# A change to a kernel

A Trainium2 kernel in raw Bass. Each change is traced through the code before it is run; then its result is given, and at the end why.

## The inputs

The reference program's inputs, by name, type and shape:

~~~text
x: float32 [6250, 128]
src: int32 [200000]
dst: int32 [200000]
L0_gnn_W1: float32 [256, 128]
L0_gnn_b1: float32 [128]
L0_gnn_W2: float32 [128, 1]
L0_gnn_b2: float32 [1]
L0_gnn_Wl: float32 [128, 128]
L0_gnn_bl: float32 [128]
L1_gnn_W1: float32 [128, 128]
L1_gnn_b1: float32 [128]
L1_gnn_R1: float32 [128, 128]
L1_gnn_W2: float32 [128, 128]
L1_gnn_b2: float32 [128]
L1_gnn_R2: float32 [128, 128]
~~~

## The kernel

This version passes the check below. Parts that the changes do not touch are left out, as marked.

~~~python
import numpy as np
from contextlib import ExitStack
import concourse.bass as bass
from concourse import mybir
from concourse.alu_op_type import AluOpType as ALU
F32 = mybir.dt.float32
BF16 = mybir.dt.bfloat16
I32 = mybir.dt.int32
U8 = mybir.dt.uint8
I16 = mybir.dt.int16
F8 = mybir.dt.float8e4
ACT = mybir.ActivationFunctionType
# ... lines 13 to 17 left out
TILES = -(-NODES // P)
# ... lines 19 to 60 left out
CAP_BY_RANK = ((25, 16, 15, 14) + (13,) * 2 + (12,) * 3 + (11,) * 4 + (10,) * 5 + (9,) * 6 + (8,) * 6 + (7,) * 5
# ... lines 62 to 65 left out
CAP = tuple(CAP_BY_RANK[rank_of_place(u)] for u in range(TILES))
CAP_ALL = sum(CAP)
FIRST = tuple(sum(CAP[0:u]) for u in range(TILES))
HOT_CAP = (11, 9, 8, 8, 7, 7, 7)
HOTS = RANGES
CAP_LEFT = tuple(HOT_CAP[u // RANGE] if u % RANGE == 0 else CAP[u] for u in range(TILES))
WCOLS = RCOLS + P
assert WCOLS == 2 * BANK and len(HOT_CAP) == HOTS and all(CAP_LEFT[u] <= CAP[u] for u in range(TILES))
TINY = 1e-30
assert max(CAP) <= NEAR
# ... lines 76 to 90 left out
def gnn(nc, x_in, src_in, dst_in, w1_in, b1_in, w2_in, b2_in, wl_in, bl_in,
# ... lines 92 to 109 left out
    with ExitStack() as whole:
# ... lines 111 to 684 left out
        with ExitStack() as ctx:
# ... lines 686 to 772 left out
            def _(dve):
# ... lines 774 to 847 left out
                for u in range(TILES):
                    own.did(dve.memset(cap[:, u:u + 1], float(CAP[u])))
# ... lines 850 to 899 left out
        with ExitStack() as ctx:
            sb, ps, sem = tensors(ctx)
            at = sb("l_at", [P, 1])
# ... lines 903 to 922 left out
            def _(dve):
                def body(t, blocks, before):
                    base = t * 2 + before * 6 + 1
                    dve.wait_ge(v_did, base)
                    dve.tensor_copy(at[:, :], row_info[:, bass.ds(t, 1), 0]).then_inc(v_did, 1)
                    dve.tensor_copy(left[:, :], row_info[:, bass.ds(t, 1), 1]).then_inc(v_did, 1)
                    with dve.Fori(0, blocks) as b:
# ... lines 930 to 932 left out
                        dve.tensor_scalar(where[:, :], at[:, :], float(EDGES_PAD - BLOCK), None,
                                          ALU.min).then_inc(v_did, 1)
                        dve.wait_ge(v_did, done + 1)
                        dve.sem_inc(where_made, 1)
                        dve.tensor_scalar(at[:, :], at[:, :], float(BLOCK), None, ALU.add).then_inc(v_did, 1)
                        dve.tensor_scalar(valid[:, :], iota_block[:, :], left[:, :], None,
                                          ALU.is_lt).then_inc(v_did, 1)
                        dve.wait_ge(v_did, done + 3)
                        dve.tensor_scalar(left[:, :], left[:, :], float(-BLOCK), None,
                                          ALU.add).then_inc(v_did, 1)
                        dve.wait_ge(block_fetched, n * 16 + 16)
                        dve.scalar_tensor_tensor(shifted[:, :], fetched[:, :], float(-ZERO_ROW), valid[:, :],
                                                 ALU.add, ALU.mult).then_inc(v_did, 1)
                        dve.wait_ge(v_did, done + 5)
                        dve.wait_ge(block_written, n * 32 + 1)
                        dve.tensor_scalar(laid[:, :], shifted[:, :], float(ZERO_ROW), None,
                                          ALU.add).then_inc(v_did, 1)
                        dve.wait_ge(v_did, done + 6)
                        dve.sem_inc(block_laid, 1)
                with is_slow(dve):
                    dve.sem_inc(v_did, 1)
                    dve.sem_inc(block_laid, 1)
                    tile_loop(dve, body)
            @block.gpsimd
            def _(pool):
                def body(t, blocks, before):
                    with pool.Fori(0, blocks) as b:
                        n = before + b
                        pool.wait_ge(where_made, n + 1)
                        pool.wait_ge(block_laid, n + 1)
                        turn(pool, turns)
                        pool.indirect_dma_start(fetched[:, :], None, nbrs,
                                                bass.IndirectOffsetOnAxis(where[:, 0:1], 0)
                                                ).then_inc(block_fetched, 16)
                with is_slow(pool):
                    tile_loop(pool, body)
            @block.sync
            def _(sp):
                def body(t, blocks, before):
                    first = tile_value(sp, G_OFF, t, SLOTS_MAX // GROUP - BLOCK // GROUP)
                    with sp.Fori(0, blocks) as b:
                        n = before + b
                        sp.wait_ge(block_written, n * 32 + 1)
                        turn(sp, turns)
                        sp.wait_ge(block_laid, n + 2)
                        at_group = nc.s_assert_within(
                            first + b * (BLOCK // GROUP), 0, (SLOTS_MAX - BLOCK) // GROUP,
                            skip_runtime_bounds_check_because="SLOTS_MAX bounds all tiles' slots")
                        sp.dma_start(slots[:, bass.ds(at_group * GROUP, BLOCK)],
                                     laid[:, :]).then_inc(block_written, 16)
                        sp.dma_start(slot_tile[:, bass.ds(at_group, BLOCK // GROUP)],
                                     tile_ids[0:1, bass.ds(t, 1), :].squeeze(1)).then_inc(block_written, 16)
                with is_slow(sp):
                    sp.sem_inc(block_written, 1)
                    tile_loop(sp, body)
                    total = tile_value(sp, B_OFF, LTILES - 1, BLOCKS_MAX)
                    sp.wait_ge(block_written, total * 32 + 33)
                    turn(sp, turns)
        SELECTS = RANGES * TILES
        CHUNK = RANGE
        CHUNKS_OF = TILES // CHUNK
        AT_END = SELECTS
        def allowed_at(caps, g, ahead):
            return g * SELECTS // sum(caps) - ahead
        def ring_places(caps, tiles, ring, flows):
            places, recent, at = [], [], 0
            for n in range(tiles):
                size = caps[n % TILES]
                if at + size > ring:
                    at = 0
                under = [m for m, first, end in recent if first < at + size and at < end]
                recent = [r for r in recent if not (r[1] < at + size and at < r[2])] + [(n, at, at + size)]
                places.append((at, max(under + [n - flows]) + 1))
                at += size
            return places
        def landed_counts(caps, tiles, flows):
            sums, counts = [0] * flows, []
            for n in range(tiles):
                sums[n % flows] += 16 * caps[n % TILES]
                counts.append(sums[n % flows])
            return counts
# ... lines 1014 to 1023 stand in the diff
        FOURS = TILES // COLS * COLS
        MASK_AT = ((1, 4, 6), (3, 7, 9))
        whole_mask = ExitStack()
        mask_r = whole_mask.enter_context(nc.sbuf_tensor("mask_r", [P, TILES, TILES], F32))
        with nc.cleanup_on_exit(), ExitStack() as ctx:
            sb, ps, _ = tensors(ctx)
            sem = nc.alloc_semaphore
            own_b = sb("a_own_b", [P, TILES + 1, D])
            minus_bt = sb("a_minus_bt", [P, NODES_PAD])
            source = [sb(f"a_source{e}", [P, CHUNK, D]) for e in range(2)]
            parts = sb("a_parts", [P, TILES, 3, D], BF16)
            pick_row = [sb(f"a_pick_row{e}", [P, WCOLS], BF16) for e in range(A_PICKS)]
            choice = [sb(f"a_choice{e}", [P, CHUNK, WCOLS], F8) for e in range(3)]
            hidden = [sb(f"a_hidden{e}", [P, RCOLS]) for e in range(A_HIDDEN)]
            mask_t = sb("a_mask_t", [P, RCOLS])
            ring = sb("a_ring", [P, A_RING, D])
            value = sb("a_value", [P, CAP_ALL])
            same = sb("a_same", [P, CAP_ALL + 1])
            inner = sb("a_inner", [P, CAP_ALL])
            run = sb("a_run", [P, CAP_ALL])
            to_node = sb("a_to_node", [P, CAP_ALL])
            spare = sb("a_spare", [P, CAP_ALL])
            cell = sb("a_cell", [P, CAP_ALL], I32)
            row_at = sb("a_row_at", [P, TILES], I32)
            far_rows = sb("a_far_rows", [P, GROUP, D])
            far_slots = sb("a_far_slots", [P, GROUP], I32)
            far_tile = sb("a_far_tile", [1, 1], I32)
            far_logit = sb("a_far_logit", [P, GROUP])
            far_value = sb("a_far_value", [P, GROUP])
            far_cell = sb("a_far_cell", [P, GROUP], I32)
            w2_col = sb("a_w2_col", [P, 2 * WIDTH - 1])
            minus_w2 = sb("a_minus_w2", [P, P])
            w2_row = sb("a_w2_row", [P, D])
            b2 = sb("a_b2", [P, 1])
            wide = [ps(f"a_wide{q}", [P, 2 * BANK]) for q in range(2)]
            logits = ps("a_logits", [P, 2 * BANK])
            turned = ps("a_turned", [P, HEAD, D])
            mask_turned = ps("a_mask_turned", [P, HEAD, P])
            w2_clear = sem("a_w2_clear")
            own_loaded = [sem(f"a_own_loaded{a}") for a in range(RANGES)]
            own_turned = sem("a_own_turned")
            bt_made = sem("a_bt_made")
            source_loaded = [sem(f"a_source_loaded{e}") for e in range(2)]
            rest_made = sem("a_rest_made")
            parts_made = sem("a_parts_made")
            pick_loaded = [sem(f"a_pick_loaded{e}") for e in range(A_PICKS)]
            choice_made = sem("a_choice_made")
            choice_stored = [sem(f"a_choice_stored{e}") for e in range(3)]
            selected = sem("a_selected")
            taken = sem("a_taken")
            dotted = sem("a_dotted")
            masks_made = sem("a_masks_made")
            masks_turned = sem("a_masks_turned")
            masks_copied = sem("a_masks_copied")
            landed = [sem(f"a_landed{f}") for f in range(A_FLOWS)]
            rows_did = sem("a_rows_did")
            cells_did = sem("a_cells_did")
            logit_made = sem("a_logit_made")
            weight_made = sem("a_weight_made")
            value_made = sem("a_value_made")
            cells_stored = sem("a_cells_stored")
            slots_laid = sem("a_slots_laid")
            far_loaded = sem("a_far_loaded")
            far_gathered = [sem(f"a_far_gathered{e}") for e in range(2)]
            far_used = sem("a_far_used")
            far_did = sem("a_far_did")
            far_logits_made = sem("a_far_logits_made")
            far_weighed = sem("a_far_weighed")
            far_valued = sem("a_far_valued")
            far_added = [sem(f"a_far_added{e}") for e in range(2)]
            block = ctx.enter_context(nc.Block())
            @block.sync
            def _(sp):
                def load_source(c):
                    if c >= 2:
                        sp.wait_ge(parts_made, 3 * (c - 1))
                    sp.dma_start(source[c % 2][:, :, :],
                                 table_a[c * RCOLS:(c + 1) * RCOLS, :].rearrange("(t p) f -> p t f", p=P)
                                 ).then_inc(source_loaded[c % 2], 16)
                def store_choice(m):
                    a, c, e = m // CHUNKS_OF, m % CHUNKS_OF, m % 3
                    sp.wait_ge(choice_made, CHUNK * (m + 1))
                    sp.dma_start(chosen[a, :, c * CHUNK:(c + 1) * CHUNK, :],
                                 choice[e][:, :, :].bitcast(U8)).then_inc(choice_stored[e], 16)
                def lay_slots(t):
                    if t:
                        sp.wait_ge(slots_laid, 32 * t)
                    first = sp.value_load(tile_info[0:1, QUICK_OFF + t:QUICK_OFF + t + 1], min_val=0,
                                          max_val=SPARE_GROUP)
                    sp.dma_start(slots[:, bass.ds(first * GROUP, NEAR - CAP[t])], near[:, t, CAP[t]:NEAR]
                                 ).then_inc(slots_laid, 16)
                    sp.dma_start(slot_tile[:, bass.ds(first, BLOCK // GROUP)], tile_ids[0:1, t, :]
                                 ).then_inc(slots_laid, 16)
                def lay_left(i):
                    sp.wait_ge(slots_laid, 32 * (TILES + i))
                    first = sp.value_load(tile_info[0:1, HOT_OFF + i:HOT_OFF + i + 1], min_val=0,
                                          max_val=SPARE_GROUP)
                    sp.dma_start(slots[:, bass.ds(first * GROUP, NEAR - HOT_CAP[i])],
                                 near_left[:, i, HOT_CAP[i]:NEAR]).then_inc(slots_laid, 16)
                    sp.dma_start(slot_tile[:, bass.ds(first, BLOCK // GROUP)], tile_ids[0:1, i * RANGE, :]
                                 ).then_inc(slots_laid, 16)
                def load_own(a):
                    sp.dma_start(own_b[:, a * RANGE:(a + 1) * RANGE, :], rows_by_rank[a, :, :, OWN_B_AT:OWN_H_AT]
                                 ).then_inc(own_loaded[a], 16)
                load_source(0)
                load_own(0)
                load_source(1)
                for a in range(1, RANGES):
                    load_own(a)
                sp.wait_ge(w2_clear, 1)
                sp.dma_start(w2_col[:, WIDTH - 1:WIDTH], w2_in).then_inc(w_loaded, 16)
                sp.dma_start(w2_row[:, :], bc(w2_in.rearrange("k o -> o k"), [P, D])).then_inc(w_loaded, 16)
                sp.dma_start(b2[:, :], bc(b2_in.rearrange("(o n) -> o n", o=1), [P, 1])).then_inc(w_loaded, 16)
                for m in range(RANGES * CHUNKS_OF):
                    if m + 2 < CHUNKS_OF:
                        load_source(m + 2)
                    store_choice(m)
                    if m < TILES:
                        lay_slots(m)
                for i in range(HOTS):
                    lay_left(i)
                bodies = bodies_of(sp)
                sp.wait_ge(slots_laid, 32 * (TILES + HOTS))
                with sp.Fori(0, bodies) as j:
                    sp.wait_ge(far_used, j + 1)
                    turn(sp, turns)
                    sp.dma_start(far_slots[:, :], slots[:, bass.ds(j * GROUP, GROUP)]).then_inc(far_loaded, 16)
                    sp.dma_start(far_tile[:, :], slot_tile[:, bass.ds(j, 1)]).then_inc(far_loaded, 16)
                for e in range(3):
                    sp.wait_ge(choice_stored[e], len(range(e, RANGES * CHUNKS_OF, 3)) * 16)
            @block.gpsimd
            def _(pool):
                def gather_tile(u):
                    at, after = A_PLACES[u]
                    if after > 0:
                        pool.wait_ge(logit_made, after)
                    for j in range(CAP[u]):
                        g = FIRST[u] + j
                        if g >= A_RING and g % 2 == 0:
                            pool.wait_ge(taken, allowed_at(CAP, g, 0))
                        pool.indirect_dma_start(ring[:, at + j, :], None, table_a,
                                                bass.IndirectOffsetOnAxis(near[:, u, j:j + 1], 0)
                                                ).then_inc(landed[u % A_FLOWS], 16)
                def store_tile(u):
                    pool.wait_ge(value_made, u + 1)
                    for j in range(FIRST[u], FIRST[u] + CAP[u]):
                        pool.indirect_dma_start(mask_cells, bass.IndirectOffsetOnAxis(cell[:, j:j + 1], 0),
                                                value[:, j:j + 1], None).then_inc(cells_stored, 16)
                for u in range(TILES + A_BEHIND):
                    if u < TILES:
                        gather_tile(u)
                    if u >= A_BEHIND:
                        store_tile(u - A_BEHIND)
                bodies = bodies_of(pool)
                pool.sem_inc(far_used, 1)
                with pool.Fori(0, bodies) as j:
                    pool.wait_ge(far_loaded, j * 32 + 32)
                    turn(pool, turns)
                    for s in range(GROUP):
                        pool.indirect_dma_start(far_rows[:, s, :], None, table_a,
                                                bass.IndirectOffsetOnAxis(far_slots[:, s:s + 1], 0)
                                                ).then_inc(far_gathered[s % 2], 16)
                    pool.wait_ge(far_valued, j + 1)
                    pool.wait_ge(cells_stored, CAP_ALL * 16)
                    turn(pool, turns)
                    for s in range(GROUP):
                        pool.indirect_dma_start(mask_cells, bass.IndirectOffsetOnAxis(far_cell[:, s:s + 1], 0),
                                                far_value[:, s:s + 1], None, compute_op=ALU.add
                                                ).then_inc(far_added[s % 2], 16)
                        pool.wait_ge(far_added[s % 2], j * 32 + (16 + s // 2 * 16))
                        turn(pool, turns)
                    pool.sem_inc(far_used, 1)
            @block.scalar
            def _(act):
                def load_pick(n):
                    a, s, e = n // TILES, n % TILES, n % A_PICKS
                    if n >= A_PICKS:
                        act.wait_ge(choice_made, n - A_PICKS + 1)
                    act.dma_start(pick_row[e][:, :], bc(picks[s:s + 1, a * WCOLS:(a + 1) * WCOLS], [P, WCOLS])
                                  ).then_inc(pick_loaded[e], 16)
                def convert(c, m):
                    if m == 0:
                        act.wait_ge(source_loaded[c % 2], (c // 2 + 1) * 16)
                    else:
                        act.wait_ge(rest_made, 2 * c + m)
                    act.copy(parts[:, c * CHUNK:(c + 1) * CHUNK, m, :], source[c % 2][:, :, :]).then_inc(parts_made, 1)
                def negate_own(a, h, first, count):
                    u = a * RANGE + first
                    act.wait_ge(own_turned, 2 * a + h + 1)
                    act.mul(minus_bt[:, u * P:(u + count) * P], turned[:, 0:count, :].rearrange("p c m -> p (c m)"),
                            -1.0).then_inc(bt_made, 1)
                def make_masks(a):
                    act.wait_ge(dotted, (a + 1) * TILES)
                    if a:
                        act.wait_ge(masks_turned, 2 * a)
                    act.activation(mask_t[:, :], logits[:, 0:RCOLS], ACT.Sigmoid, bias=b2[:, :]).then_inc(masks_made, 1)
                def weigh_tile(u):
                    mine = slice(FIRST[u], FIRST[u] + CAP[u])
                    act.wait_ge(logit_made, u + 1)
                    act.activation(value[:, mine], value[:, mine], ACT.Sigmoid, bias=b2[:, :]
                                   ).then_inc(weight_made, 1)
                for n in range(A_PICKS):
                    load_pick(n)
                for half in HALVES:
                    negate_own(0, *half)
                for m in range(3):
                    convert(0, m)
                act.wait_ge(w_loaded, (3 + 3) * 16)
                for n in range(SELECTS):
                    a, s = n // TILES, n % TILES
                    c, m = s // CHUNK + 1, s % CHUNK
                    if a == 0 and c < CHUNKS_OF and m in (0, 2, 4):
                        convert(c, m // 2)
                    if n + A_PICKS < SELECTS:
                        load_pick(n + A_PICKS)
                    if a < RANGES - 1 and s in TURN_AT:
                        negate_own(a + 1, *HALVES[TURN_AT.index(s)])
                    if a and s == 2:
                        make_masks(a - 1)
                    for u in range(TILES):
                        if n == WEIGHED_AT[u] + 1:
                            weigh_tile(u)
                for u in range(TILES):
                    if WEIGHED_AT[u] + 1 >= SELECTS:
# ... lines 1248 to 1256 left out
            def _(pe):
# ... lines 1258 to 1264 left out
                def select(n):
                    a, s, q, e = n // TILES, n % TILES, n % 2, n // CHUNK % 3
                    if a == 0 and s % CHUNK == 0:
                        pe.wait_ge(parts_made, 3 * (s // CHUNK + 1))
                    pe.wait_ge(choice_made, n + 1)
                    if n >= 2:
                        pe.wait_ge(taken, n - 1)
                    for part in range(3):
                        for lo_c, hi_c in ((0, BANK), (BANK, RCOLS)):
                            last = pe.matmul(wide[q][:, lo_c:hi_c], parts[:, s, part, :],
                                             choice[e][:, s % CHUNK, lo_c:hi_c], start=(part == 0),
# ... lines 1276 to 1284 left out
                def dot(a, first, count):
                    pe.wait_ge(taken, a * TILES + first + count)
# ... lines 1287 to 1307 left out
                for n in range(SELECTS):
# ... lines 1309 to 1318 left out
                    for half, at in zip(HALVES, MASK_AT):
                        if a and s == at[1]:
# ... lines 1321 to 1325 left out
            def _(dve):
                rows = Count(dve, rows_did)
                cells = Count(dve, cells_did)
                def split(c, m):
                    dve.wait_ge(parts_made, 3 * c + m + 1)
                    dve.tensor_tensor(source[c % 2][:, :, :], source[c % 2][:, :, :],
                                      parts[:, c * CHUNK:(c + 1) * CHUNK, m, :], ALU.subtract).then_inc(rest_made, 1)
                def compare(n):
                    m, s = n // CHUNK, n % CHUNK
                    dve.wait_ge(pick_loaded[n % A_PICKS], (n // A_PICKS + 1) * 16)
                    if s == 0 and m >= 3:
                        dve.wait_ge(selected, CHUNK * (m - 2))
                        dve.wait_ge(choice_stored[m % 3], m // 3 * 16)
                    dve.tensor_scalar(choice[m % 3][:, s, :], pick_row[n % A_PICKS][:, :], one_up[:, :], None,
                                      ALU.is_equal, saturate=False).then_inc(choice_made, 1)
                def take(n):
                    a, s = n // TILES, n % TILES
                    dve.wait_ge(selected, n + 1)
                    if s == 0:
                        dve.wait_ge(bt_made, 2 * a + 2)
                    if n >= A_HIDDEN:
                        dve.wait_ge(dotted, n - A_HIDDEN + 1)
                    dve.tensor_tensor(hidden[n % A_HIDDEN][:, :], wide[n % 2][:, 0:RCOLS],
                                      minus_bt[:, a * RCOLS:(a + 1) * RCOLS], ALU.max).then_inc(taken, 1)
                def copy_masks(a, h, first, count):
                    u = a * RANGE + first
                    dve.wait_ge(masks_turned, 2 * a + h + 1)
                    by_four = mask_turned[:, 0:count, :].rearrange("p c (g r) -> p c r g", r=WIDTH)
                    for g in range(COLS):
                        dve.tensor_scalar(mask_r[:, u:u + count, 0:FOURS].rearrange("p c (r g) -> p c r g", g=COLS)[:, :, :, g],
                                          by_four[:, :, 0:FOURS // COLS, g], TINY, None, ALU.max)
                    dve.tensor_scalar(mask_r[:, u:u + count, FOURS:TILES], mask_turned[:, 0:count, FOURS // COLS:FOURS // COLS + 1],
                                      TINY, None, ALU.max).then_inc(masks_copied, 1)
                def find_cells():
                    cells.did(dve.memset(inner[:, :], 1.0))
                    cells.did(dve.memset(same[:, :], 0.0))
                    cells.did(dve.tensor_scalar(row_at[:, :], node_i[:, :], PITCH_BITS, None,
                                                ALU.logical_shift_left))
                    for u in range(TILES):
                        mine = slice(FIRST[u], FIRST[u] + CAP[u])
                        cells.did(dve.tensor_copy(to_node[:, mine], near[:, u, 0:CAP[u]]))
                        cells.did(dve.tensor_scalar(spare[:, mine], iota_block[:, 0:CAP[u]], float(ZERO_ROW + 1), None,
                                                    ALU.add))
                    cells.wait()
                    for u in range(TILES):
                        cells.did(dve.memset(inner[:, FIRST[u] + CAP[u] - 1:FIRST[u] + CAP[u]], 0.0))
                    cells.wait()
                    cells.did(dve.tensor_tensor(same[:, 1:CAP_ALL], to_node[:, 0:CAP_ALL - 1], to_node[:, 1:CAP_ALL],
                                                ALU.is_equal))
                    cells.wait()
                    cells.did(dve.tensor_tensor(same[:, 1:CAP_ALL + 1], same[:, 1:CAP_ALL + 1], inner[:, :], ALU.mult))
                    cells.wait()
                    cells.did(dve.tensor_tensor_scan(run[:, :], same[:, 0:CAP_ALL], bc(ones[:, 0:1], [P, CAP_ALL]),
                                                     0.0, ALU.mult, ALU.add))
                    cells.did(dve.tensor_scalar(inner[:, :], same[:, 1:CAP_ALL + 1], -1.0, 1.0, ALU.mult, ALU.add))
                    cells.did(dve.tensor_tensor(to_node[:, :], to_node[:, :], spare[:, :], ALU.subtract))
                    cells.wait()
                    cells.did(dve.scalar_tensor_tensor(to_node[:, :], to_node[:, :], fast[:, :], inner[:, :], ALU.mult,
                                                       ALU.mult))
                    cells.wait()
                    cells.did(dve.tensor_tensor(cell[:, :], to_node[:, :], spare[:, :], ALU.add))
                    cells.wait()
                    for u in range(TILES):
                        mine = slice(FIRST[u], FIRST[u] + CAP[u])
                        cells.did(dve.tensor_tensor(cell[:, mine], cell[:, mine],
                                                    bc(row_at[:, u:u + 1], [P, CAP[u]]), ALU.bitwise_or))
                    cells.wait()
                def weigh_tile(u):
                    at, size = A_PLACES[u][0], CAP[u]
                    full, mine = [P, size, D], ring[:, at:at + size, :]
                    dve.wait_ge(landed[u % A_FLOWS], A_LANDED[u])
                    if u % RANGE == 0:
                        dve.wait_ge(own_loaded[u // RANGE], 16)
                    rows.did(dve.tensor_tensor(mine, mine, bc(own_b[:, u:u + 1, :], full), ALU.add))
                    rows.wait()
                    rows.did(dve.scalar_tensor_tensor(mine, mine, 0.0, bc(w2_row[:, :].unsqueeze(1), full),
                                                      ALU.max, ALU.mult))
                    rows.wait()
                    dve.tensor_reduce(value[:, FIRST[u]:FIRST[u] + size], mine, AX.X, ALU.add).then_inc(logit_made, 1)
                def value_tile(u):
                    mine = slice(FIRST[u], FIRST[u] + CAP[u])
                    dve.wait_ge(weight_made, u + 1)
                    dve.scalar_tensor_tensor(value[:, mine], value[:, mine], TINY, run[:, mine], ALU.max, ALU.mult
                                             ).then_inc(value_made, 1)
                dve.memset(w2_col[:, :], 0.0).then_inc(w2_clear, 1)
                split(0, 0)
                for n in range(3):
                    compare(n)
                split(0, 1)
                dve.wait_ge(w_loaded, (3 + 3) * 16)
                dve.tensor_scalar(minus_w2[:, :], bc(w2_col[:, WIDTH - 1:WIDTH], [P, P]), -1.0, None, ALU.mult
                                  ).then_inc(w2_clear, 1)
                for n in range(SELECTS):
                    a, s = n // TILES, n % TILES
                    if n + 3 < SELECTS:
                        compare(n + 3)
                    take(n)
# ... lines 1423 to 1429 stand in the diff
                            copy_masks(a - 1, *half)
                    for u in range(TILES):
                        if n == WEIGHED_AT[u]:
                            weigh_tile(u)
                        if n == VALUED_AT[u]:
                            value_tile(u)
                for u in range(TILES):
                    if WEIGHED_AT[u] == AT_END:
                        weigh_tile(u)
                for u in range(TILES):
                    if VALUED_AT[u] == AT_END:
                        value_tile(u)
                for half in HALVES:
                    copy_masks(RANGES - 1, *half)
                bodies = bodies_of(dve)
                dve.sem_inc(far_did, 1)
                with dve.Fori(0, bodies) as j:
                    did = j * 4 + 1
                    dve.wait_ge(far_loaded, j * 32 + 32)
                    turn(dve, turns)
                    tile = dve.value_load(far_tile[0:1, 0:1], min_val=0, max_val=TILES - 1)
                    for e in range(2):
                        dve.wait_ge(far_gathered[e], j * 32 + 32)
                    dve.wait_ge(far_did, did)
                    full = [P, GROUP, D]
                    dve.tensor_tensor(far_rows[:, :, :], far_rows[:, :, :], bc(own_b[:, bass.ds(tile, 1), :], full),
                                      ALU.add).then_inc(far_did, 1)
                    dve.tensor_tensor(far_cell[:, :], far_slots[:, :],
                                      bc(row_at[:, bass.ds(tile, 1)], [P, GROUP]), ALU.bitwise_or
                                      ).then_inc(far_did, 1)
                    dve.wait_ge(far_did, did + 2)
                    turn(dve, turns)
                    dve.scalar_tensor_tensor(far_rows[:, :, :], far_rows[:, :, :], 0.0,
                                             bc(w2_row[:, :].unsqueeze(1), full), ALU.max, ALU.mult
                                             ).then_inc(far_did, 1)
                    dve.wait_ge(far_did, did + 3)
                    turn(dve, turns)
                    dve.tensor_reduce(far_logit[:, :], far_rows[:, :, :], AX.X, ALU.add).then_inc(far_did, 1)
                    dve.wait_ge(far_did, did + 4)
                    dve.sem_inc(far_logits_made, 1)
                    dve.wait_ge(far_weighed, j + 1)
                    turn(dve, turns)
                    dve.tensor_scalar(far_value[:, :], far_value[:, :], TINY, None, ALU.max).then_inc(far_valued, 1)
        BLOCKS = SELECTS
        M_RING = 8
        SCALED = 6
        AHEAD = 4
        FIN_AT = (3, 5, 8, 14)
        ROWS_AT = 24
        ROWS_STORED = 16 * RANGE
        PILED = tuple(u for u in range(TILES) if u % 3 != 2)
        STRAIGHT = tuple(u for u in range(TILES) if u not in PILED)
        def piled_by(k):
            return k // TILES * len(PILED) + sum(u <= k % TILES for u in PILED)
        with ExitStack() as ctx:
            sb, ps, sem = tensors(ctx)
            h_row = sb("b_h_row", [P, TILES, D])
            pick_f = sb("b_pick_f", [P, TILES, TILES])
            onehot = [sb(f"b_onehot{e}", [P, SCALED, P], BF16) for e in range(3)]
            mass = [sb(f"b_mass{e}", [P, RANGE, P]) for e in range(M_RING)]
            flat = [mass[e][:, :, :].rearrange("p c m -> p (c m)") for e in range(M_RING)]
            pile = [sb(f"b_pile{e}", [P, RCOLS]) for e in range(2)]
            h_t = [sb(f"b_h_t{e}", [P, RCOLS]) for e in range(2)]
            xh = [sb(f"b_xh{e}", [P, RANGE, 2 * D]) for e in range(2)]
            x = [xh[e][:, :, 0:D] for e in range(2)]
            h1 = [xh[e][:, :, D:2 * D] for e in range(2)]
            per_mask = sb("b_per_mask", [P, RCOLS])
            half = sb("b_half", [P, RCOLS])
            emb_t = sb("b_emb_t", [P, RCOLS])
            wl = sb("b_wl", [P, D])
            bl = sb("b_bl", [1, D])
            stats = sb("b_stats", [P, RANGE, 6])
            mean = sb("b_mean", [P, RANGE])
            spread = sb("b_spread", [P, RANGE])
            rstd = sb("b_rstd", [P, RANGE])
            agg = [ps(f"b_agg{e}", [P, 2 * BANK]) for e in range(2)]
            totals = [ps(f"b_totals{e}", [P, 2 * BANK]) for e in range(2)]
            product = [agg[e][:, :].rearrange("p (c m) -> p c m", m=D) for e in range(2)]
            rows_loaded = [sem(f"b_rows_loaded{a}") for a in range(RANGES)]
            mass_loaded = [sem(f"b_mass_loaded{e}") for e in range(M_RING)]
# ... lines 1510 to 1747 left out
        LEFT_FIRST = tuple(sum(CAP_LEFT[0:u]) for u in range(TILES))
# ... lines 1749 to 1755 left out
        PLACES, LANDED = (ring_places(CAP_LEFT, LAYERS * TILES, RING, FLOWS),
                          landed_counts(CAP_LEFT, LAYERS * TILES, FLOWS))
        REDUCED_AT = tuple(reduced_at(CAP_LEFT, u, LAG) for u in range(TILES))
        def halved_sizes(size):
# ... lines 1760 to 1763 left out
            return tuple(sizes)
        HALVED = tuple(halved_sizes(CAP_LEFT[u]) for u in range(TILES))
        def halved_at():
            places, end = [], 0
            for u in range(TILES):
# ... lines 1769 to 1772 left out
                places.append(tuple(n if n < SELECTS - 1 else AT_END for n in mine))
            return tuple(places)
        HALVED_AT = halved_at()
        STAGED_AT = tuple(HALVED_AT[a * RANGE + RANGE - 1][-1] for a in range(RANGES))
        assert all(at + 4 * STEP < (a + 1) * TILES + OWN_AT[0] for a, at in enumerate(STAGED_AT[0:RANGES - 1]))
        assert REDUCED_AT[FAR_TILES - 1] <= FAR_AT < STAGED_AT[0]
        assert sum(CAP_LEFT[0:FAR_TILES]) <= RING and REDUCED_AT[RANGES * RANGE - TAIL - 1] <= AT_END
        assert all(at + 5 * STEP < SELECTS for at in STAGED_AT[0:RANGES - 1]) and STAGED_AT[RANGES - 1] == AT_END
        with ExitStack() as ctx:
# ... lines 1782 to 1791 left out
            source = [sb(f"c_source{e}", [P, CHUNK, D]) for e in range(2)]
            parts = sb("c_parts", [P, TILES, 3, D], BF16)
            choice = [sb(f"c_choice{e}", [P, CHUNK, WCOLS], F8) for e in range(3)]
# ... lines 1795 to 1817 left out
            taken = sem("c_taken")
# ... lines 1819 to 1845 left out
            def _(sp):
# ... lines 1847 to 1851 left out
                def load_choice(n):
                    a, c, e = n // CHUNKS_OF % RANGES, n % CHUNKS_OF, n % 3
                    if n >= 3:
                        sp.wait_ge(selected, CHUNK * (n - 2))
                    sp.dma_start(choice[e][:, :, :].bitcast(U8),
                                 chosen[a, :, c * CHUNK:(c + 1) * CHUNK, :]).then_inc(choice_loaded[e], 16)
# ... lines 1858 to 1863 left out
                def load_source(layer, c):
# ... lines 1865 to 1867 left out
                    sp.dma_start(source[i % 2][:, :, :],
                                 table1[layer % 2][c * CHUNK * P:(c + 1) * CHUNK * P, :].rearrange(
# ... lines 1870 to 1902 left out
            def _(pool):
                def node_of(u):
                    return bass.IndirectOffsetOnAxis(row_info[:, u, 2:3], 0)
                def gather_tile(layer, u):
                    n = layer * TILES + u
                    at, after = PLACES[n]
# ... lines 1909 to 1911 left out
                    for j in range(CAP_LEFT[u]):
                        g = LEFT_FIRST[u] + j
                        if g >= FREE and g % 2 == 0:
                            pool.wait_ge(taken, layer * SELECTS + allowed_at(CAP_LEFT, g, AHEAD_BY))
                        pool.indirect_dma_start(ring[:, at + j, :], None, table1[layer % 2],
# ... lines 1917 to 1954 left out
            def _(act):
                def convert(layer, c, m):
# ... lines 1957 to 1961 left out
                    act.copy(parts[:, c * CHUNK:(c + 1) * CHUNK, m, :], source[i % 2][:, :, :]).then_inc(parts_made, 1)
# ... lines 1963 to 1983 left out
                for layer in range(LAYERS):
                    for m in range(3):
                        convert(layer, 0, m)
                    for n in range(TILES):
                        c, m = n // CHUNK + 1, n % CHUNK
# ... lines 1989 to 2006 left out
            def _(pe):
# ... lines 2008 to 2016 left out
                def select(layer, n):
                    a, s = n // TILES, n % TILES
                    no, m = layer * SELECTS + n, (layer * SELECTS + n) // CHUNK
                    q, e = no % 3, m % 3
                    if a == 0 and s % CHUNK == 0:
                        pe.wait_ge(parts_made, 3 * (layer * CHUNKS_OF + s // CHUNK + 1))
                    if s % CHUNK == 0:
                        pe.wait_ge(choice_loaded[e], (m // 3 + 1) * 16)
                    if no >= 3:
                        pe.wait_ge(taken, no - 2)
                    for part in range(3):
                        for lo_c, hi_c in ((0, BANK), (BANK, WCOLS)):
                            last = pe.matmul(wide[q][:, lo_c:hi_c], parts[:, s, part, :],
                                             choice[e][:, s % CHUNK, lo_c:hi_c], start=(part == 0),
# ... lines 2031 to 2068 left out
                for layer in range(LAYERS):
                    for n in range(SELECTS):
# ... lines 2071 to 2089 left out
            def _(dve):
                def split(layer, c, m):
                    i = layer * CHUNKS_OF + c
                    dve.wait_ge(parts_made, 3 * i + m + 1)
                    dve.tensor_tensor(source[i % 2][:, :, :], source[i % 2][:, :, :],
                                      parts[:, c * CHUNK:(c + 1) * CHUNK, m, :], ALU.subtract).then_inc(rest_made, 1)
                def take(layer, n):
                    no, s = layer * SELECTS + n, n % TILES
                    side, found = (even, odd)[s % 2], wide[no % 3][:, 0:WCOLS]
                    dve.wait_ge(selected, no + 1)
                    if s < 2:
                        if s == 0 and no:
                            dve.wait_ge(merged, no // TILES)
                        dve.tensor_copy(side[:, :], found).then_inc(taken, 1)
                    else:
                        dve.wait_ge(taken, no - 1)
                        dve.tensor_tensor(side[:, :], side[:, :], found, ALU.max).then_inc(taken, 1)
                def merge(layer, a):
                    no = range_no(layer, a)
                    dve.wait_ge(taken, (no + 1) * TILES)
# ... lines 2110 to 2119 left out
                def reduce(layer, u, step):
                    n, no = layer * TILES + u, range_no(layer, u // RANGE)
                    at, _ = PLACES[n]
# ... lines 2123 to 2128 left out
                    lower, upper = ring[:, at:at + half, :], ring[:, at + size - half:at + size, :]
# ... lines 2130 to 2181 left out
                for layer in range(LAYERS):
# ... lines 2183 to 2187 left out
                    for n in range(SELECTS):
                        a, s = n // TILES, n % TILES
                        take(layer, n)
                        c = s // CHUNK + 1
                        if a == 0 and c < CHUNKS_OF and s % CHUNK in (0, 2):
                            split(layer, c, s % CHUNK // 2)
# ... lines 2194 to 2213 left out
                    for u in range(TILES):
                        for step in range(len(HALVED[u])):
                            if HALVED_AT[u][step] == AT_END and u < TILES - TAIL:
# ... lines 2217 to 2219 left out
                    for u in range(TILES - TAIL, TILES):
                        assert REDUCED_AT[u] == AT_END or u < TILES - 1
                        for step in range(len(HALVED[u])):
                            if HALVED_AT[u][step] == AT_END:
# ... lines 2224 to 2244 left out
~~~

## The check

Each version is built for the chip and then run in the instruction-level simulator with its race detector on. The run must end, and the outputs must be finite and agree with the reference within bounds. A version can fail by a data race, a semaphore race, a deadlock, NaN or inf, wrong values, a read of memory that it has not written, or a refusal by the build. The simulator fills memory that was never written with NaN and refuses most reads of bytes that still belong to an earlier tile.

## Change 1, to the kernel above

~~~diff
--- before.py
+++ after.py
@@ -1014,10 +1014,12 @@
         def reduced_at(caps, u, lag):
             n = -(-sum(caps[0:u + 1]) * SELECTS // sum(caps)) + lag
             return n if n < SELECTS - 1 else AT_END
-        A_RING, A_FLOWS, A_LAG, A_BEHIND, A_PICKS = 38, 10, 5, 5, 6
+        A_RING, A_FLOWS, A_EARLY, A_BEHIND, A_PICKS = 38, 10, 16, 5, 6
         A_PLACES, A_LANDED = ring_places(CAP, TILES, A_RING, A_FLOWS), landed_counts(CAP, TILES, A_FLOWS)
-        WEIGHED_AT = tuple(reduced_at(CAP, u, A_LAG) for u in range(TILES))
-        VALUED_AT = tuple(at + 3 if at + 3 < SELECTS else AT_END for at in WEIGHED_AT)
+        A_FIRST = 4
+        WEIGHED_AT = tuple(max(reduced_at(CAP, u, -A_EARLY), A_FIRST + u) for u in range(TILES))
+        CELLS_AT = WEIGHED_AT[1] + 1
+        VALUED_AT = tuple(max(at + 3, CELLS_AT) if at + 3 < SELECTS else AT_END for at in WEIGHED_AT)
         TURN_AT = (5, 10)
         COLS, A_HIDDEN = 4, 5
         WIDTH = P // COLS
@@ -1423,7 +1425,7 @@
                     c = s // CHUNK + 1
                     if a == 0 and c < CHUNKS_OF and s % CHUNK in (0, 2):
                         split(c, s % CHUNK // 2)
-                    if n == CHUNK:
+                    if n == CELLS_AT:
                         find_cells()
                     for half, at in zip(HALVES, MASK_AT):
                         if a and s == at[2]:
~~~

### Trace

1. The hunks, in the diff's order.
 - Constants: `A_LAG` = 5 goes and `A_EARLY` = 16 comes. `A_RING` stays 38, and `A_FLOWS`, `A_BEHIND` and `A_PICKS` keep their values.
 - `A_FIRST` = 4 is new. `WEIGHED_AT` becomes the larger of `reduced_at(CAP, u, -A_EARLY)` and `A_FIRST + u`. This sets when DVE and ACT weigh tile u, touching `ring`, `value`, `landed` and `logit_made`.
 - `CELLS_AT` is new, and `VALUED_AT` gets it as a floor. This touches `value`, `run` and `value_made`.
 - `if n == CHUNK` becomes `if n == CELLS_AT`. This moves `find_cells()`, which writes `cell`, `run`, `same`, `inner`, `to_node`, `spare` and `row_at`.

2. Sizes. `WCOLS == 2 * BANK` is 1024 with a bank of 512 fp32, so `RCOLS` = 896 and RANGE = 7. `len(HOT_CAP) == HOTS` gives RANGES = 7. Hence TILES = 49 and SELECTS = 343. The printed caps are 70 + 26 + 36 + 44 + 50 + 54 + 48 + 35 = 363 over 35 tiles. The other 14 are left out; at 1 to 7 each, CAP_ALL lies in 377 to 461. The ratio r = 343/CAP_ALL is then about 0.74 to 0.91.

3. `WEIGHED_AT`. With G = sum(CAP[0:u+1]), `reduced_at` gives ceil(G·r) − 16. It used to give ceil(G·r) + 5. For the last tile G = CAP_ALL, so n = 343 − 16 = 327. This is below 342, so it is not `AT_END`. The other branch of the max is 4 + 48 = 52, so 327 stands.

4. Is `run` ready for `value_tile`? `VALUED_AT` is at least `CELLS_AT`, and in one trip of n `find_cells()` stands before `value_tile(u)`. `find_cells` ends in `cells.wait()`. The pool reads `cell` only after `value_made`, which DVE raises later still. That closes this order. `AT_END` tiles are valued after the loop, hence after the cells as well.

5. Are the ACT and DVE orders of tiles still consistent? Both terms of the max do not fall as u grows, so tiles are weighed in order and `logit_made >= u + 1` names the right tile. ACT weighs at `WEIGHED_AT[u] + 1` behind that wait, and `value_tile` waits on `weight_made`. `w2_row` is guarded by the `w_loaded` wait before the loop, and `own_b` by `own_loaded`. Data order holds wherever the engines get that far.

6. Can the rows of tile u have landed at the new, earlier position? DVE runs `take(n)` and then `weigh_tile(u)`, whose first line is `dve.wait_ge(landed[u % A_FLOWS], A_LANDED[u])`. `landed` is raised only by the pool's gathers, and `A_LANDED[u]` counts all of tile u's. The pool's gather of row g ≥ 38 with g even is behind `pool.wait_ge(taken, allowed_at(CAP, g, 0))`, that is g·343 // CAP_ALL. The diff does not alter this wait. `taken` rises once per `take`, so at `weigh_tile` in trip n it can reach only n + 1.

7. Early trips. Rows 0 to 37 have no `taken` wait, so a tile with G ≤ 38 can land early, subject to its ring place.

8. First tile with an even g ≥ 38. That g needs `taken` at least 38·r, which is 28 or more. As an example, take CAP_ALL = 435 and G = 39: `WEIGHED_AT` is ceil(30.75) − 16 = 15, so DVE has 16 takes. Row 38 wants 38·343 // 435 = 29. DVE waits on `landed`, the pool waits on `taken` ≥ 29, and only DVE can raise `taken`.

9. Does this depend on the hidden caps? In general the last even g of a tile is at least G − 2, needing about G·r − 2.9 or more. The available count is ceil(G·r) − 15, which is below G·r − 14. The gap is over 11 takes for any r in the range. The other branch offers 5 + u, so it helps only where G·r is not well above u. With few tiles inside the first 38 rows it is far below 28.

10. Last tile, as a check free of the rank map. At n = 327 `taken` is 328. Its last even row g ≥ CAP_ALL − 2 needs at least floor(343 − 1.82) = 341. This wait also cannot be met. With the former lag of 5, the counts stood above the need, so the old schedule had no such cycle.

11. Can something break the cycle? VectorE's queue is strict FIFO by the Trainium skill's PSUM page, so later takes do not pass the blocked wait, and the pool's gathers follow its wait in its own stream. Whether `A_LAG` is named in left-out lines cannot be seen. The forecast is a hang in the mask phase at the first tile that owns a row past 38, with DVE on `landed` and the pool on `taken`, certain on every schedule.

Verdict before the run: it deadlocks (chance of passing: 3 in 100).

### Result

The version deadlocked.

~~~text
DeadlockException: Deadlock detected!
simulate(): machine quiescent with 42 timeline(s) still parked — deadlock:
  core 0 I-10780: parked on SemWait { wait: SyncWait { sync_type: semaphore, id: 179, ant_name: Some("a_logit_made"), wait_mode: sem_ge_imm, wait_value: Some(3), wait_reg: None }, receive_overhead_ns: 8 }
  core 0 I-11850: parked on SemWait { wait: SyncWait { sync_type: semaphore, id: 162, ant_name: Some("a_taken"), wait_mode: sem_ge_imm, wait_value: Some(24), wait_reg: None }, receive_overhead_ns: 29 }
  core 0 I-15657: parked on SemWait { wait: SyncWait { sync_type: semaphore, id: 169, ant_name: Some("a_landed2"), wait_mode: sem_ge_imm, wait_value: Some(160), wait_reg: None }, receive_overhead_ns: 7 }
[cut]
~~~

## Trying a fix

Step 8 found it. VectorE's `a_landed2` >= 160 is tile 2; `a_logit_made` >= 3 is ScalarE's `weigh_tile(2)`, and `a_taken` >= 24 likely TensorE's `dot(0, 20, 4)`. The pool needs `taken` >= 28 or more for row 38. Its pacing must move with `A_EARLY`; the old lag of 5 is added.

~~~diff
--- before.py
+++ after.py
@@ -1163,5 +1163,5 @@
                         g = FIRST[u] + j
                         if g >= A_RING and g % 2 == 0:
-                            pool.wait_ge(taken, allowed_at(CAP, g, 0))
+                            pool.wait_ge(taken, allowed_at(CAP, g, A_EARLY + 5))
                         pool.indirect_dma_start(ring[:, at + j, :], None, table_a,
                                                 bass.IndirectOffsetOnAxis(near[:, u, j:j + 1], 0)
~~~

Each row of tile u now needs at most floor(g·r) - 21 takes, below the ceil(G·r) - 15 made before it is weighed. Ring places and `landed` counts stay guarded by `logit_made`, so `taken` only paces. `store_tile(u - 6)` needs a value made no later than `WEIGHED_AT[u]`, which holds because six tiles advance both terms by at least 3 and the floor `CELLS_AT`, which is `WEIGHED_AT[1] + 1`, lies below `WEIGHED_AT[6]`. The remaining risk is an ordering in left-out lines that leaned on the later pace. Chance of passing: 87 in 100.

The patched version passed the check.

The run confirms that moving the pool's `taken` waits 21 takes earlier ends the deadlock without a reported race; the patched version was not run on a chip. The patch cures the fault and adds no order. It gives up part of the pacing of gathers against takes. The extra 5 was not tested alone; by the arithmetic `A_EARLY` is enough. The 28 for row 38, and the advance of at least 3 over six tiles, rest on step 2's guess at the left-out caps.

## Why change 1 failed

A pacing wait in the producer may ask for no more progress than the consumer has made where it waits for the item. With G the rows through a tile and r = 343/CAP_ALL, the early branch of `WEIGHED_AT` leaves ceil(G·r) − 15 takes for a need near G·r. Before the change the lag of 5 protected these lines: ceil(G·r) + 6 takes had been made, or all 343 for the tiles weighed at `AT_END`. A chip would hang too, since these are real semaphore waits on in-order queues.

The trace in hindsight. The forecast was right. Steps 6 and 9 decided it: the takes available, ceil(G·r) − 15, against a need within 3 of G·r. The recount holds: 363 over 35 tiles, 38·343 // 435 = 29, trip 15 with 16 takes, and 328 against 341 for the last tile. Steps 2, 8 and 9 worked around the left-out caps with a range and an example. The result settles the tile left open there: it is tile 2, and DVE is on `landed` as step 11 said. The pool's half of the cycle is not in the printed message; the pass of the patched version, which changes only that wait, bears it out. The trace named no second fault, and the run showed none.

To carry over. When a consumer is moved earlier in an unrolled schedule, compare the progress count it has raised at its new place with the count that its producer's pacing wait demands for the last item it consumes.
